# A change to a kernel

A Trainium2 kernel in Tile for eight cores. Each change is traced through the code before it is run; then its result is given, and at the end why.

## The inputs

From the reference program:

~~~python
kernel_name = 'mk_seq_preln_d1_jaxref_r8_046dd5'
~~~

The reference program's inputs, by name, type and shape, before any split over the cores:

~~~text
L0_attn_hidden_states: bfloat16 [8, 512, 256]
L0_attn_q_w: bfloat16 [2048, 256]
L0_attn_q_b: bfloat16 [2048]
L0_attn_k_w: bfloat16 [2048, 256]
L0_attn_k_b: bfloat16 [2048]
L0_attn_v_w: bfloat16 [2048, 256]
L0_attn_v_b: bfloat16 [2048]
L0_attn_a_w: bfloat16 [16, 256]
L0_attn_a_b: bfloat16 [16]
L0_attn_b_w: bfloat16 [16, 256]
L0_attn_b_b: bfloat16 [16]
L0_attn_og_w: bfloat16 [2048, 256]
L0_attn_o_w: bfloat16 [256, 2048]
L0_attn_o_b: bfloat16 [256]
L0_ffn_w_fc: bfloat16 [640, 256]
L0_ffn_w_proj: bfloat16 [256, 640]
~~~

## The kernel

This version passes the check below.

~~~python
import concourse.bass as bass
import concourse.tile as tile
from concourse import mybir
from concourse.masks import make_identity
F32 = mybir.dt.float32
BF16 = mybir.dt.bfloat16
AF = mybir.ActivationFunctionType
ALU = mybir.AluOpType
NH, D, H, L = 16, 128, 256, 512
NT = L // 128
HF = 640
NF = HF // 128
BLOCKS = [(0, 1), (2,), (3,)]
NB = len(BLOCKS)
LN_EPS = 1e-5
NORM_EPS2 = float(D) * 1e-24
def input_shard_spec():
    return {"L0_attn_hidden_states": (("core_a", "core_b", "hbm"), None, None)}
def kernel(tc, ins, outs):
    nc = tc.nc
    x_d = ins["L0_attn_hidden_states"][0]
    out_d = outs[0]
    import contextlib
    with contextlib.ExitStack() as es:
        cst = es.enter_context(tc.sbuf_pool(name="cst", bufs=1))
        wk = es.enter_context(tc.sbuf_pool(name="wk", bufs=4))
        ps = es.enter_context(tc.psum_pool(name="ps", bufs=4))
        dr = es.enter_context(tc.tile_pool(name="dr", bufs=1, space=bass.MemoryType.DRAM))
        def mm(shape, dtype=F32, name="mm"):
            return ps.tile(shape, dtype, tag="mm", name=name)
        def opb(c, shape, name="op"):
            return ps.tile(shape, F32, tag=f"op{c}", name=name, bufs=1)
        ET = mybir.EngineType
        es.enter_context(tc.manual_schedule(engines={ET.PE, ET.Activation, ET.DVE, ET.Pool, ET.SP}))
        xt = cst.tile([128, NT, H], BF16, name="xt")
        xv = x_d.rearrange("(t p) f -> p t f", p=128)
        nc.sync.dma_start(out=xt[:, 0:2, :], in_=xv[:, 0:2, :])
        nc.scalar.dma_start(out=xt[:, 2:4, :], in_=xv[:, 2:4, :])
        qkb_row = cst.tile([32, D], BF16, name="qkb_row")
        nc.scalar.dma_start(out=qkb_row[0:16, :], in_=ins["L0_attn_q_b"][:].rearrange("(h d) -> h d", d=D))
        nc.scalar.dma_start(out=qkb_row[16:32, :], in_=ins["L0_attn_k_b"][:].rearrange("(h d) -> h d", d=D))
        wT = {}
        for nm in ("q", "k", "v", "og"):
            wT[nm] = cst.tile([128, 2, NH * D], BF16, name=f"w{nm}T")
        bwT = cst.tile([128, 2, NH], BF16, name="bwT")
        owT = cst.tile([128, NH, H], BF16, name="owT")
        fcT = cst.tile([128, 2, HF], BF16, name="fcT")
        pjT = cst.tile([128, NF, H], BF16, name="pjT")
        vb = cst.tile([128, NH * D], BF16, name="vb")
        ob = cst.tile([128, H], BF16, name="ob")
        bb = cst.tile([128, NH], BF16, name="bb")
        def wload(nm, g):
            sl = slice(g * 512, (g + 1) * 512)
            nc.sync.dma_start_transpose(out=wT[nm][:, :, sl], in_=ins[f"L0_attn_{nm}_w"][sl, :])
        def wrest(nm):
            dst, src = {"ow": (owT, "L0_attn_o_w"), "fc": (fcT, "L0_ffn_w_fc"), "pj": (pjT, "L0_ffn_w_proj"),
                        "bw": (bwT, "L0_attn_b_w")}[nm]
            nc.sync.dma_start_transpose(out=dst[:], in_=ins[src][:, :])
        wload("q", 0)
        wload("k", 0)
        wrest("bw")
        nc.sync.dma_start(out=bb[:], in_=ins["L0_attn_b_b"][:].partition_broadcast(128))
        for g in range(1, 4):
            wload("q", g)
            wload("k", g)
        wload("v", 0)
        wload("og", 0)
        nc.sync.dma_start(out=vb[:], in_=ins["L0_attn_v_b"][:].partition_broadcast(128))
        nc.sync.dma_start(out=ob[:], in_=ins["L0_attn_o_b"][:].partition_broadcast(128))
        wrest("fc")
        wrest("pj")
        wrest("ow")
        late = [lambda: (wload("og", 1), wload("v", 1)), lambda: (wload("og", 2), wload("v", 2)),
                lambda: (wload("og", 3), wload("v", 3)), lambda: None]
        wz = cst.tile([128, 512], BF16, name="wz")
        nc.vector.memset(wz[:], 0.0)
        eps_t = cst.tile([128, 1], F32, name="eps_t")
        nc.vector.memset(eps_t[:], LN_EPS)
        ones_c = cst.tile([128, 1], BF16, name="ones_c")
        nc.vector.memset(ones_c[:], 1.0)
        ones_f = cst.tile([128, 128], F32, name="ones_f")
        nc.gpsimd.memset(ones_f[:], 1.0)
        ptz = [cst.tile([128, 8, 128], BF16, name=f"pt{i}") for i in range(2)]
        for one in ptz:
            nc.gpsimd.memset(one[:], 0.0)
        dummy = cst.tile([128, 1], F32, name="dummy")
        nc.scalar.activation(dummy[:], eps_t[:], AF.Sqrt)
        ident = cst.tile([128, 128], BF16, name="ident")
        make_identity(nc, ident[:])
        mask = cst.tile([128, 64], BF16, name="mask")
        nc.gpsimd.memset(mask[:], 1.0)
        for c in range(2):
            half = mask[c * 64:(c + 1) * 64, :]
            nc.gpsimd.affine_select(out=half, in_=half, compare_op=ALU.is_ge, fill=0.0, base=0,
                                    pattern=[[1, 64]], channel_multiplier=-1)
        def warm(n, cols=512):
            wps = mm([128, 512], name="warm")
            for _ in range(n):
                nc.tensor.matmul(wps[:, 0:cols], lhsT=wz[:, 0:128], rhs=wz[:, 0:cols], start=True, stop=True)
        warm(10)
        I32 = mybir.dt.int32
        def rsqrt_steps(eng, w, y, n, nm):
            ti = wk.tile([128, n], I32, name=f"nt{nm}", bufs=2)
            a = wk.tile([128, n], F32, name=f"na{nm}", bufs=2)
            eng.tensor_scalar(ti[:], w.bitcast(I32), 1, None, ALU.arith_shift_right)
            yield
            eng.tensor_scalar(y.bitcast(I32), ti[:], -1.0, 1597463007.0, ALU.mult, ALU.add)
            yield
            for _ in range(2):
                eng.tensor_tensor(a[:], y, y, ALU.mult)
                yield
                eng.scalar_tensor_tensor(a[:], a[:], -0.5, w, ALU.mult, ALU.mult)
                yield
                eng.scalar_tensor_tensor(y, a[:], 1.5, y, ALU.add, ALU.mult)
                yield
        def normalize(eng, dst, src, mean, rs):
            if eng == "act":
                nb = wk.tile([128, 1], F32, name="nb")
                nc.vector.scalar_tensor_tensor(nb[:], mean, -1.0, rs, ALU.mult, ALU.mult)
                nc.scalar.activation(dst, src, AF.Identity, scale=rs, bias=nb[:])
            else:
                eng.tensor_scalar(dst, src, mean, rs, ALU.subtract, ALU.mult)
        hsT = cst.tile([128, 2, L], BF16, name="hsT")
        mv1 = cst.tile([128, NT, 2], F32, name="mv1")
        rs1 = cst.tile([128, NT], F32, name="rs1")
        st1 = wk.tile([128, NT, 6], F32, name="st1", bufs=1)
        def stats(*ts):
            for t in ts:
                nc.vector.bn_stats(out=st1[:, t, :], in_=xt[:, t, :])
        def aggr(*ts):
            for t in ts:
                nc.vector.bn_aggr(out=mv1[:, t, :], in_=st1[:, t, :])
        def std(half):
            hl = slice(2 * half, 2 * half + 2)
            nc.scalar.activation(rs1[:, hl], mv1[:, hl, 1], AF.Sqrt, bias=eps_t[:])
        def rstd(half):
            hl = slice(2 * half, 2 * half + 2)
            nc.vector.reciprocal(rs1[:, hl], rs1[:, hl])
        def norm_T(t, copy):
            hs = wk.tile([128, H], BF16, name="hs1")
            normalize(nc.vector, hs[:], xt[:, t, :], mv1[:, t, 0:1], rs1[:, t:t + 1])
            tp = mm([128, 2, 128], BF16, name="tp1")
            for kb in range(2):
                nc.tensor.transpose(tp[:, kb, :], hs[:, kb * 128:(kb + 1) * 128], ident[:])
            copy(hsT[:, :, t * 128:(t + 1) * 128], tp[:])
        bps = opb(0, [128, 512], name="bps")[:].bitcast(BF16)[:, 0:32]
        nc.tensor.transpose(bps, qkb_row[:], ident[0:32, 0:32])
        qkb = cst.tile([128, 32], F32, name="qkb")
        stats(0, 1)
        aggr(0, 1)
        std(0)
        stats(2, 3)
        rstd(0)
        aggr(2, 3)
        std(1)
        norm_T(0, nc.scalar.copy)
        warm(1, 256)
        norm_T(1, nc.scalar.copy)
        rstd(1)
        warm(1, 256)
        norm_T(2, nc.scalar.copy)
        norm_T(3, nc.vector.tensor_copy)
        nc.vector.tensor_copy(qkb[:], bps)
        side = []
        pace = [1]
        def pull(n):
            for _ in range(n * pace[0]):
                ready = [one for one in side if not one[1]]
                for one in side:
                    one[1] = max(one[1] - 1, 0)
                for one in sorted(ready, key=lambda one: (one[2], one[3] == turn[0])):
                    try:
                        one[1] = next(one[0]) or 0
                        turn[0] += 1
                        one[3] = turn[0]
                        break
                    except StopIteration:
                        side.remove(one)
        turn = [1]
        def add(gen, rank=1):
            side.append([gen, 0, rank, 0])
        qT = cst.tile([128, NH, L], BF16, name="qT")
        kT = cst.tile([128, NH, L], BF16, name="kT")
        ssq = {}
        rn = cst.tile([128, 4, 2, 4, NT], F32, name="rn")
        rqd = dr.tile([64, 128], BF16, name="rqd")
        rqbc = cst.tile([128, NH, L], BF16, name="rqbc")
        sqs = {}
        K_ON_DVE = (0, 1, 2, 3, 5, 8, 11, 14)
        Q_SQ_DVE = (4, 7, 9, 12, 15)
        def qk_proj(h):
            for j, (nm, dst) in enumerate(zip("qk", (qT, kT))):
                p = (opb(j, [128, L], name="qk") if h % 3 == 2 else mm([128, L], name="qk"))[:]
                for kb in range(2):
                    nc.tensor.matmul(p, lhsT=wT[nm][:, kb, h * D:(h + 1) * D], rhs=hsT[:, kb, :],
                                     start=kb == 0, stop=kb == 1)
                bias = qkb[:, j * 16 + h:j * 16 + h + 1]
                if j == 1 and h in K_ON_DVE:
                    nc.vector.tensor_scalar(dst[:, h, :], p, bias, None, ALU.add)
                    pull(1)
                else:
                    nc.scalar.activation(dst[:, h, :], p, AF.Identity, bias=bias)
        def qk_sq(h):
            for j in (1, 0):
                dst = (qT, kT)[j]
                sq = wk.tile([128, L], BF16, name=f"sq{j}")
                eng = nc.gpsimd if j == 0 and h not in Q_SQ_DVE else nc.vector
                eng.tensor_tensor(sq[:], dst[:, h, :], dst[:, h, :], ALU.mult)
                if eng is nc.vector:
                    pull(1)
                sqs[h, j] = sq
        def qk_sums(h):
            if h % 4 == 0:
                ssq[h // 4] = ps.tile([128, 2, 4, NT], F32, name="ssq", tag="y", bufs=2)
            for j in (1, 0):
                sq = sqs.pop((h, j))
                for t in range(NT):
                    nc.tensor.matmul(ssq[h // 4][:, j, h % 4, t:t + 1], lhsT=sq[:, t * 128:(t + 1) * 128],
                                     rhs=ones_c[:], start=True, stop=True)
        bz = cst.tile([128, NT, NH], F32, name="bz")
        beta = cst.tile([128, NH, NT], F32, name="beta")
        rkb = cst.tile([128, NH, NT], F32, name="rkb")
        def norm_begin(g):
            w = wk.tile([128, 32], F32, name="nw", bufs=2)
            nc.vector.tensor_scalar(w[:], ssq[g][:].rearrange("p a h t -> p (a h t)"), NORM_EPS2, None,
                                    ALU.max)
            return w
        def norm_steps(g, w):
            y = rn[:, g, :, :, :].rearrange("p a h t -> p (a h t)")
            yield from rsqrt_steps(nc.vector, w[:], y, 32, "n")
            rqb = wk.tile([128, 16], BF16, name="rqb", bufs=2)
            nc.vector.tensor_copy(rqb[:], rn[:, g, 0, :, :].rearrange("p h t -> p (h t)"))
            nc.vector.tensor_tensor(rkb[:, g * 4:(g + 1) * 4, :], rn[:, g, 1, :, :],
                                    beta[:, g * 4:(g + 1) * 4, :], ALU.mult)
            yield 4
            rqp = mm([16, 128], BF16, name="rqp")
            nc.tensor.transpose(rqp[:], rqb[:], ident[:])
            yield 2
            rqs = wk.tile([16, 128], BF16, name="rqs", bufs=2)
            nc.vector.tensor_copy(rqs[:], rqp[:])
            nc.sync.dma_start(out=rqd[g * 16:(g + 1) * 16, :], in_=rqs[:])
            src = rqd[g * 16:(g + 1) * 16, :].rearrange("a b -> (a b)")
            nc.sync.dma_start(out=rqbc[:, g * 4:(g + 1) * 4, :].rearrange("p h l -> p (h l)"),
                              in_=src.partition_broadcast(128))
            late.pop(0)()
            yield
        def beta_logits():
            bp = mm([128, NT, NH], name="bp")
            for t in range(NT):
                for kb in range(2):
                    nc.tensor.matmul(bp[:, t, :], lhsT=hsT[:, kb, t * 128:(t + 1) * 128], rhs=bwT[:, kb, :],
                                     start=kb == 0, stop=kb == 1)
            nc.vector.tensor_tensor(bz[:], bp[:], bb[:].unsqueeze(1).to_broadcast([128, NT, NH]), ALU.add)
        def betas():
            nc.scalar.activation(beta[:].rearrange("p h t -> p t h"), bz[:], AF.Softplus)
        tern = {}
        fsc = cst.tile([128, 1], F32, name="fsc")
        def tern_steps(w, nm):
            wf = w[:].rearrange("p a b -> p (a b)")
            n = wf.shape[1]
            C = n // 5
            lo = cst.tile([128, n], BF16, name=f"lo{nm}")
            I16 = mybir.dt.int16
            nc.vector.tensor_scalar(lo[:].bitcast(I16), wf.bitcast(I16), 0x7FFF, None, ALU.bitwise_and)
            yield 3
            p = mm([128, 1], name=f"abp{nm}")
            for c in range(n // 128):
                nc.tensor.matmul(p[:], lhsT=lo[:, c * 128:(c + 1) * 128], rhs=ones_c[:], start=c == 0,
                                 stop=c == n // 128 - 1)
            yield 1
            s = cst.tile([128, 1], F32, name=f"abs{nm}")
            nc.vector.tensor_copy(s[:], p[:])
            yield 3
            p = mm([128, 1], name=f"abt{nm}")
            nc.tensor.matmul(p[:], lhsT=ones_f[:], rhs=s[:], start=True, stop=True)
            yield 1
            m = cst.tile([128, 1], F32, name=f"mean{nm}")
            nc.vector.tensor_scalar(m[:], p[:], 1.0 / (n * 128), 1e-5, ALU.mult, ALU.max)
            yield
            th = cst.tile([128, 2], F32, name=f"th{nm}")
            nc.vector.tensor_scalar(th[:, 0:1], m[:], 0.7, None, ALU.mult)
            nc.vector.tensor_scalar(th[:, 1:2], m[:], -0.7, None, ALU.mult)
            yield
            nc.vector.tensor_scalar(lo[:], wf, th[:, 1:2], None, ALU.is_lt)
            yield
            nc.vector.tensor_scalar(wf, wf, th[:, 0:1], None, ALU.is_gt)
            yield
            for c in range(5):
                cs = slice(c * C, (c + 1) * C)
                nc.gpsimd.tensor_tensor(wf[:, cs], wf[:, cs], lo[:, cs], ALU.subtract)
                yield
            tern[nm] = m
        def tern_all():
            yield from tern_steps(fcT, "fc")
            yield from tern_steps(pjT, "pj")
            nc.vector.tensor_tensor(fsc[:], tern["fc"][:], tern["fc"][:], ALU.mult)
            nc.vector.tensor_tensor(fsc[:], fsc[:], tern["pj"][:], ALU.mult)
            yield
        x1 = cst.tile([128, NT, H], F32, name="x1")
        fin = cst.tile([128, NT, H], BF16, name="fin")
        hs2T = cst.tile([128, 2, L], BF16, name="hs2T")
        items = []
        for b, tl in enumerate(BLOCKS):
            n = 8 // len(tl)
            items += [(b, list(range(h, h + n)), tl) for h in range(0, NH, n)]
        nj = len(items)
        vs, scs, pts, grs, ops, gos, ys = {}, {}, {}, {}, {}, {}, {}
        def v_piece(J, i):
            b, hl, tl = items[J]
            t = tl[i % len(tl)]
            h0 = hl[0] if len(tl) == 2 else hl[4 * i]
            p = opb(i, [128, 512], name="v")
            for kb in range(2):
                nc.tensor.matmul(p[:], lhsT=hsT[:, kb, t * 128:(t + 1) * 128],
                                 rhs=wT["v"][:, kb, h0 * D:h0 * D + 512], start=kb == 0, stop=kb == 1)
            v = wk.tile([128, 512], BF16, name="v_sb", bufs=4)
            nc.vector.tensor_tensor(v[:], p[:], vb[:, h0 * D:h0 * D + 512], ALU.add)
            for hh in range(4):
                vs[J, h0 + hh, t] = v[:, hh * D:(hh + 1) * D]
        def pairs(J):
            b, hl, tl = items[J]
            return [(h, t) for h in hl for t in tl]
        def stage_s(J):
            sp = mm([128, 8, 64], name="S")
            for n, (h, t) in enumerate(pairs(J)):
                for c in range(2):
                    tk = slice(t * 128 + c * 64, t * 128 + c * 64 + 64)
                    nc.tensor.matmul(sp[c * 64:(c + 1) * 64, n, :], lhsT=kT[:, h, tk], rhs=qT[:, h, tk],
                                     start=True, stop=True, skip_group_check=True)
            scs[J] = sp, wk.tile([128, 8, 64], BF16, name="sc", bufs=2)
        def stage_sc(J, pr):
            sp, sc = scs[J]
            for n, (h, t) in list(enumerate(pairs(J)))[pr * 4:pr * 4 + 4]:
                nc.scalar.activation(sc[:, n, :], sp[:, n, :], AF.Copy, scale=rkb[:, h, t:t + 1])
        def stage_pt(J):
            sc = scs.pop(J)[1]
            for c in range(2):
                cs = slice(c * 64, (c + 1) * 64)
                eng = nc.vector
                eng.tensor_tensor(ptz[J % 2][cs, :, cs], sc[cs, :, :],
                                  mask[cs, :].unsqueeze(1).to_broadcast([64, 8, 64]), ALU.mult)
                pull(1)
        def stage_pv(J):
            op = [opb(c, [128, 4, 128]) for c in range(2)]
            for n, (h, t) in enumerate(pairs(J)):
                nc.tensor.matmul(op[n // 4][:, n % 4, :], lhsT=vs[J, h, t], rhs=ptz[J % 2][:, n, :], start=True,
                                 stop=True)
            ops[J] = op
        def stage_og(J, pr):
            b, hl, tl = items[J]
            hl = hl[pr * len(hl) // 2:(pr + 1) * len(hl) // 2]
            tok = slice(tl[0] * 128, (tl[-1] + 1) * 128)
            N = len(tl) * 128
            p = mm([128, len(hl), N], name="og")
            for n, h in enumerate(hl):
                for kb in range(2):
                    nc.tensor.matmul(p[:, n, :], lhsT=wT["og"][:, kb, h * D:(h + 1) * D], rhs=hsT[:, kb, tok],
                                     start=kb == 0, stop=kb == 1)
            gs = wk.tile([128, len(hl), N], BF16, name=f"gs{len(tl)}", bufs=3)
            nc.scalar.activation(gs[:], p[:], AF.Silu)
            if pr == 0:
                grs[J] = wk.tile([128, 8, 128], BF16, name="gr", bufs=3)
            gr = grs[J][:, pr * 4:pr * 4 + 4, :].rearrange("p n i -> p (n i)")
            nc.gpsimd.tensor_tensor(gr.rearrange("p (h l) -> p h l", l=N), gs[:], rqbc[:, hl[0]:hl[-1] + 1, tok],
                                    ALU.mult)
        def stage_go(J, half):
            if half == 0:
                gos[J] = wk.tile([128, 8, 128], BF16, name="go", bufs=2)
            sl = slice(half * 4, half * 4 + 4)
            nc.vector.tensor_tensor(gos[J][:, sl, :], ops[J][half][:], grs[J][:, sl, :], ALU.mult)
        def stage_y(J, half):
            b, hl, tl = items[J]
            go = gos[J]
            if b not in ys:
                ys[b] = ps.tile([128, len(tl), H], F32, name="y", tag="y", bufs=2)
                for i, t in enumerate(tl):
                    nc.tensor.matmul(ys[b][:, i, :], lhsT=ident[:], rhs=xt[:, t, :], start=i == 0, stop=False,
                                     skip_group_check=True)
                    nc.tensor.matmul(ys[b][:, i, :], lhsT=ident[:], rhs=ob[:], start=False, stop=False,
                                     skip_group_check=True)
            for n, (h, t) in list(enumerate(pairs(J)))[half * 4:half * 4 + 4]:
                nc.tensor.matmul(ys[b][:, tl.index(t), :], lhsT=go[:, n, :],
                                 rhs=owT[:, h, :], start=False, stop=h == NH - 1, skip_group_check=True)
        every = [cst.tile([128, nt, 8, H], BF16, name=f"every{b}")
                 for b, nt in enumerate(map(len, BLOCKS))]
        def send(b, i):
            t = BLOCKS[b][i]
            cc.remote_dma_broadcast_einops(every[b][:, i, :, :], fin[:, t, :], remote_sem=cc.sems[t],
                                           repeat="R p f -> S p R f")
            cc.wait_inc(cc.sems[t], 16, acquire=[every[b][:, i, :, :]])
            nc.sync.dma_start(out=out_d[:, t * 128:(t + 1) * 128, :].rearrange("r p f -> p r f"),
                              in_=every[b][:, i, :, :])
        def ffn_steps(b, last):
            t0 = BLOCKS[b][0]
            tiles = range(len(BLOCKS[b]))
            nt = len(tiles)
            N = nt * 128
            c0 = (t0 + tiles[0]) * 128
            mv = wk.tile([128, nt, 2], F32, name="mv2", bufs=2)
            rs = wk.tile([128, nt], F32, name="rs2", bufs=2)
            for n, i in enumerate(tiles):
                st = wk.tile([128, 6], F32, name="st2", bufs=2)
                nc.vector.bn_stats(out=st[:], in_=ys[b][:, i, :])
                yield
                nc.vector.bn_aggr(out=mv[:, n, :], in_=st[:])
                if last:
                    nc.scalar.activation(rs[:, n:n + 1], mv[:, n, 1:2], AF.Sqrt, bias=eps_t[:])
            yield
            if last:
                nc.vector.reciprocal(rs[:], rs[:])
                yield
            else:
                w = wk.tile([128, nt], F32, name="lw", bufs=2)
                nc.vector.tensor_scalar(w[:], mv[:, :, 1], LN_EPS, None, ALU.add)
                yield
                yield from rsqrt_steps(nc.vector, w[:], rs[:], nt, "l")
                yield 1
            hss = []
            for n, i in enumerate(tiles):
                hs = wk.tile([128, H], BF16, name="hs2")
                normalize(nc.vector if last else "act", hs[:], ys[b][:, i, :], mv[:, n, 0:1], rs[:, n:n + 1])
                hss.append(hs)
                yield
            if last:
                warm(3)
            else:
                yield 6
            for n, i in enumerate(tiles):
                t = t0 + i
                tp = mm([128, 2, 128], BF16, name="tp2")
                for kb in range(2):
                    nc.tensor.transpose(tp[:, kb, :], hss[n][:, kb * 128:(kb + 1) * 128], ident[:])
                if last:
                    nc.scalar.copy(hs2T[:, :, t * 128:(t + 1) * 128], tp[:])
                else:
                    yield 1
                    nc.vector.tensor_copy(hs2T[:, :, t * 128:(t + 1) * 128], tp[:])
                nc.scalar.copy(x1[:, t, :], ys[b][:, i, :])
                yield
            if not last:
                yield 2
            f = wk.tile([128, NF, N], BF16, name="f", bufs=2)
            for c in range(NF):
                fp = mm([128, N], name="fc")
                for kb in range(2):
                    nc.tensor.matmul(fp[:], lhsT=fcT[:, kb, c * 128:(c + 1) * 128],
                                     rhs=hs2T[:, kb, c0:c0 + N], start=kb == 0, stop=kb == 1)
                r = wk.tile([128, N], BF16, name="r")
                nc.scalar.activation(r[:], fp[:], AF.Relu)
                if not last:
                    yield 2
                nc.vector.tensor_tensor(f[:, c, :], r[:], r[:], ALU.mult)
                yield
            if not last:
                yield 2
            for n, i in enumerate(tiles):
                t = t0 + i
                pp = mm([128, H], name="pj")
                for c in range(NF):
                    nc.tensor.matmul(pp[:], lhsT=f[:, c, n * 128:(n + 1) * 128], rhs=pjT[:, c, :],
                                     start=c == 0, stop=c == NF - 1)
                yield 0 if last else 2
                nc.vector.scalar_tensor_tensor(fin[:, t, :], pp[:], fsc[:], x1[:, t, :], ALU.mult, ALU.add)
                send(b, i)
                yield
        for h in range(NH + 2):
            if h < NH:
                qk_proj(h)
            if 1 <= h <= NH:
                qk_sq(h - 1)
            if h >= 2:
                qk_sums(h - 2)
                if (h - 2) % 4 == 3:
                    add(norm_steps((h - 2) // 4, norm_begin((h - 2) // 4)), 0)
            if h == 2:
                beta_logits()
            if h == 4:
                betas()
            if h == 8:
                nc.scalar.activation(dummy[:], eps_t[:], AF.Silu)
                add(tern_all())
            if h == NH - 4:
                v_piece(0, 0)
            if h == NH - 3:
                v_piece(0, 1)
            if h == NH - 2:
                stage_og(0, 0)
            if h == NH - 1:
                stage_s(0)
                stage_sc(0, 0)
                stage_sc(0, 1)
                stage_og(0, 1)
            if h == NH:
                stage_pt(0)
                stage_og(1, 0)
            pull(2)
        stage_og(1, 1)
        for J in range(nj):
            b = items[J][0]
            more = J + 1 < nj
            ahead = J + 2 < nj
            if more:
                stage_s(J + 1)
                stage_sc(J + 1, 0)
            stage_pv(J)
            stage_go(J, 0)
            pull(2)
            stage_go(J, 1)
            pull(1)
            if ahead:
                stage_og(J + 2, 0)
            if more:
                stage_sc(J + 1, 1)
            if ahead:
                stage_og(J + 2, 1)
                pull(1)
            if more:
                v_piece(J + 1, 0)
                pull(2)
                stage_pt(J + 1)
                pull(1)
                stage_y(J, 0)
                pull(2)
                v_piece(J + 1, 1)
                pull(2)
                stage_y(J, 1)
            else:
                nc.scalar.activation(dummy[:], eps_t[:], AF.Sqrt)
                stage_y(J, 0)
                stage_y(J, 1)
                warm(2)
            pull(3)
            if items[J][1][-1] == NH - 1 and more:
                if b == 0:
                    assert not late
                    cc = es.enter_context(tc.collective(replica_groups=[list(range(8))],
                                                        shared_outs=[e[:] for e in every], sems=NT))
                add(ffn_steps(b, False), b)
                pace[0] = 2
        add(ffn_steps(NB - 1, True), NB)
        pull(10000)
~~~

## The check

Each version is built for the chip and then run in the instruction-level simulator with its race detector on. The run must end, and the outputs must be finite and agree with the reference within bounds. A version can fail by a data race, a semaphore race, a deadlock, NaN or inf, wrong values, a read of memory that it has not written, or a refusal by the build. The simulator fills memory that was never written with NaN and refuses most reads of bytes that still belong to an earlier tile. Tile gives a tile its slot at its first write; tiles of one tag take their slots in the order in which the code first writes them, while other ready work may be reordered; a deadlock over slots is found when the kernel is built.

## Change 1, to the kernel above

~~~diff
--- before.py
+++ after.py
@@ -76,6 +76,8 @@
         nc.vector.memset(wz[:], 0.0)
         eps_t = cst.tile([128, 1], F32, name="eps_t")
         nc.vector.memset(eps_t[:], LN_EPS)
+        mhalf = cst.tile([128, 2], F32, name="mhalf")
+        nc.gpsimd.memset(mhalf[:], -0.5)
         ones_c = cst.tile([128, 1], BF16, name="ones_c")
         nc.vector.memset(ones_c[:], 1.0)
         ones_f = cst.tile([128, 128], F32, name="ones_f")
@@ -113,6 +115,11 @@
                 yield
                 eng.scalar_tensor_tensor(y, a[:], 1.5, y, ALU.add, ALU.mult)
                 yield
+        def rsqrt_pool(dst, src, eps):
+            n = src.shape[-1]
+            w = wk.tile([128, n], F32, name=f"rw{n}")
+            nc.gpsimd.tensor_scalar(w[:], src, eps, None, ALU.add)
+            nc.gpsimd.tensor_tensor(dst, w[:], mhalf[:, 0:n], ALU.pow)
         def normalize(eng, dst, src, mean, rs):
             if eng == "act":
                 nb = wk.tile([128, 1], F32, name="nb")
@@ -390,79 +397,76 @@
             cc.wait_inc(cc.sems[t], 16, acquire=[every[b][:, i, :, :]])
             nc.sync.dma_start(out=out_d[:, t * 128:(t + 1) * 128, :].rearrange("r p f -> p r f"),
                               in_=every[b][:, i, :, :])
-        def ffn_steps(b, last):
-            t0 = BLOCKS[b][0]
-            tiles = range(len(BLOCKS[b]))
-            nt = len(tiles)
-            N = nt * 128
-            c0 = (t0 + tiles[0]) * 128
+        ff = {}
+        def ffn_ln(b, last=False):
+            nt = len(BLOCKS[b])
             mv = wk.tile([128, nt, 2], F32, name="mv2", bufs=2)
             rs = wk.tile([128, nt], F32, name="rs2", bufs=2)
-            for n, i in enumerate(tiles):
+            for i in range(nt):
                 st = wk.tile([128, 6], F32, name="st2", bufs=2)
                 nc.vector.bn_stats(out=st[:], in_=ys[b][:, i, :])
-                yield
-                nc.vector.bn_aggr(out=mv[:, n, :], in_=st[:])
-                if last:
-                    nc.scalar.activation(rs[:, n:n + 1], mv[:, n, 1:2], AF.Sqrt, bias=eps_t[:])
-            yield
+                nc.vector.bn_aggr(out=mv[:, i, :], in_=st[:])
             if last:
+                nc.scalar.activation(rs[:], mv[:, :, 1], AF.Sqrt, bias=eps_t[:])
                 nc.vector.reciprocal(rs[:], rs[:])
-                yield
             else:
-                w = wk.tile([128, nt], F32, name="lw", bufs=2)
-                nc.vector.tensor_scalar(w[:], mv[:, :, 1], LN_EPS, None, ALU.add)
-                yield
-                yield from rsqrt_steps(nc.vector, w[:], rs[:], nt, "l")
-                yield 1
-            hss = []
-            for n, i in enumerate(tiles):
-                hs = wk.tile([128, H], BF16, name="hs2")
-                normalize(nc.vector if last else "act", hs[:], ys[b][:, i, :], mv[:, n, 0:1], rs[:, n:n + 1])
-                hss.append(hs)
-                yield
-            if last:
-                warm(3)
-            else:
-                yield 6
-            for n, i in enumerate(tiles):
-                t = t0 + i
-                tp = mm([128, 2, 128], BF16, name="tp2")
-                for kb in range(2):
-                    nc.tensor.transpose(tp[:, kb, :], hss[n][:, kb * 128:(kb + 1) * 128], ident[:])
-                if last:
-                    nc.scalar.copy(hs2T[:, :, t * 128:(t + 1) * 128], tp[:])
-                else:
-                    yield 1
-                    nc.vector.tensor_copy(hs2T[:, :, t * 128:(t + 1) * 128], tp[:])
-                nc.scalar.copy(x1[:, t, :], ys[b][:, i, :])
-                yield
-            if not last:
-                yield 2
-            f = wk.tile([128, NF, N], BF16, name="f", bufs=2)
-            for c in range(NF):
+                rsqrt_pool(rs[:], mv[:, :, 1], LN_EPS)
+            N = nt * 128
+            ff[b] = dict(mv=mv, rs=rs, hs={}, tp={}, f=wk.tile([128, NF, N], BF16, name=f"f{nt}", bufs=1))
+        def ffn_hs(b, i, eng):
+            hs = wk.tile([128, H], BF16, name="hs2")
+            normalize(eng, hs[:], ys[b][:, i, :], ff[b]["mv"][:, i, 0:1], ff[b]["rs"][:, i:i + 1])
+            ff[b]["hs"][i] = hs
+        def ffn_tp(b, i):
+            tp = mm([128, 2, 128], BF16, name="tp2")
+            for kb in range(2):
+                nc.tensor.transpose(tp[:, kb, :], ff[b]["hs"][i][:, kb * 128:(kb + 1) * 128], ident[:])
+            ff[b]["tp"][i] = tp
+        def ffn_tc(b, i, copy):
+            t = BLOCKS[b][i]
+            copy(hs2T[:, :, t * 128:(t + 1) * 128], ff[b]["tp"][i][:])
+        def ffn_x1(b, i):
+            nc.scalar.copy(x1[:, BLOCKS[b][i], :], ys[b][:, i, :])
+        def ffn_fc(b, *cs):
+            N = len(BLOCKS[b]) * 128
+            c0 = BLOCKS[b][0] * 128
+            for c in cs:
                 fp = mm([128, N], name="fc")
                 for kb in range(2):
                     nc.tensor.matmul(fp[:], lhsT=fcT[:, kb, c * 128:(c + 1) * 128],
                                      rhs=hs2T[:, kb, c0:c0 + N], start=kb == 0, stop=kb == 1)
-                r = wk.tile([128, N], BF16, name="r")
+                r = wk.tile([128, N], BF16, name=f"r{N}")
                 nc.scalar.activation(r[:], fp[:], AF.Relu)
-                if not last:
-                    yield 2
-                nc.vector.tensor_tensor(f[:, c, :], r[:], r[:], ALU.mult)
-                yield
-            if not last:
-                yield 2
-            for n, i in enumerate(tiles):
-                t = t0 + i
-                pp = mm([128, H], name="pj")
-                for c in range(NF):
-                    nc.tensor.matmul(pp[:], lhsT=f[:, c, n * 128:(n + 1) * 128], rhs=pjT[:, c, :],
-                                     start=c == 0, stop=c == NF - 1)
-                yield 0 if last else 2
-                nc.vector.scalar_tensor_tensor(fin[:, t, :], pp[:], fsc[:], x1[:, t, :], ALU.mult, ALU.add)
-                send(b, i)
-                yield
+                nc.vector.tensor_tensor(ff[b]["f"][:, c, :], r[:], r[:], ALU.mult)
+        def ffn_pj(b, i):
+            t = BLOCKS[b][i]
+            pp = mm([128, H], name="pj")
+            for c in range(NF):
+                nc.tensor.matmul(pp[:], lhsT=ff[b]["f"][:, c, i * 128:(i + 1) * 128], rhs=pjT[:, c, :],
+                                 start=c == 0, stop=c == NF - 1)
+            nc.vector.scalar_tensor_tensor(fin[:, t, :], pp[:], fsc[:], x1[:, t, :], ALU.mult, ALU.add)
+            send(b, i)
+        DV, AC = nc.vector.tensor_copy, nc.scalar.copy
+        plan = {
+            (4, 0): lambda: ffn_ln(0),
+            (4, 2): lambda: ffn_hs(0, 0, nc.vector),
+            (4, 3): lambda: ffn_hs(0, 1, "act"),
+            (4, 5): lambda: (ffn_tp(0, 0), ffn_tp(0, 1), ffn_tc(0, 0, DV), ffn_tc(0, 1, DV)),
+            (4, 6): lambda: (ffn_x1(0, 0), ffn_x1(0, 1)),
+            (4, 7): lambda: ffn_fc(0, 0),
+            (5, 1): lambda: ffn_fc(0, 1),
+            (5, 2): lambda: ffn_fc(0, 2),
+            (5, 3): lambda: ffn_fc(0, 3),
+            (5, 4): lambda: ffn_fc(0, 4),
+            (5, 6): lambda: ffn_pj(0, 0),
+            (5, 7): lambda: ffn_pj(0, 1),
+            (6, 0): lambda: ffn_ln(1),
+            (6, 4): lambda: ffn_hs(1, 0, "act"),
+            (6, 5): lambda: (ffn_tp(1, 0), ffn_tc(1, 0, DV), ffn_x1(1, 0)),
+            (6, 6): lambda: ffn_fc(1, 0, 1),
+            (6, 7): lambda: ffn_fc(1, 2, 3, 4),
+            (7, 1): lambda: ffn_pj(1, 0),
+        }
         for h in range(NH + 2):
             if h < NH:
                 qk_proj(h)
@@ -499,43 +503,50 @@
             b = items[J][0]
             more = J + 1 < nj
             ahead = J + 2 < nj
+            def slot(k, n):
+                plan.get((J, k), lambda: None)()
+                pull(n)
             if more:
                 stage_s(J + 1)
                 stage_sc(J + 1, 0)
+            slot(0, 0)
             stage_pv(J)
             stage_go(J, 0)
-            pull(2)
             stage_go(J, 1)
-            pull(1)
+            slot(1, 2)
             if ahead:
                 stage_og(J + 2, 0)
             if more:
                 stage_sc(J + 1, 1)
+            slot(2, 0)
             if ahead:
                 stage_og(J + 2, 1)
-                pull(1)
+            slot(3, 1)
             if more:
                 v_piece(J + 1, 0)
-                pull(2)
+                slot(4, 2)
                 stage_pt(J + 1)
+                slot(5, 1)
+                stage_y(J, 0)
+                slot(6, 2)
+                v_piece(J + 1, 1)
                 pull(1)
-                stage_y(J, 0)
-                pull(2)
-                v_piece(J + 1, 1)
-                pull(2)
-                stage_y(J, 1)
             else:
                 nc.scalar.activation(dummy[:], eps_t[:], AF.Sqrt)
                 stage_y(J, 0)
-                stage_y(J, 1)
-                warm(2)
-            pull(3)
-            if items[J][1][-1] == NH - 1 and more:
-                if b == 0:
-                    assert not late
-                    cc = es.enter_context(tc.collective(replica_groups=[list(range(8))],
-                                                        shared_outs=[e[:] for e in every], sems=NT))
-                add(ffn_steps(b, False), b)
-                pace[0] = 2
-        add(ffn_steps(NB - 1, True), NB)
-        pull(10000)
+            stage_y(J, 1)
+            slot(7, 2)
+            if J == 3:
+                pull(1000)
+                assert not late and not side
+                cc = es.enter_context(tc.collective(replica_groups=[list(range(8))],
+                                                    shared_outs=[e[:] for e in every], sems=NT))
+        b = NB - 1
+        ffn_ln(b, True)
+        warm(3)
+        ffn_hs(b, 0, nc.vector)
+        ffn_tp(b, 0)
+        ffn_tc(b, 0, AC)
+        ffn_fc(b, *range(NF))
+        ffn_x1(b, 0)
+        ffn_pj(b, 0)
~~~

### Trace

**Step 1. Hunks in order.**
- `mhalf`: new [128,2] F32 tile in `cst`, Pool memset to -0.5.
- `rsqrt_pool`: new Pool helper, tags `rw2`/`rw1`, writing `rs` from `mv`.
- `ffn_steps` is split into plain functions `ffn_ln` … `ffn_pj`. Tags `f`, `r` become `f2`/`f1` (one buffer) and `r256`/`r128`; `lw` goes. A `plan` dict keys them by (J, slot).
- Loop over J: the `pull` calls become `slot(k, n)` with other counts and places. The collective opens after J = 3, following `pull(1000)`. `pace` stays 1. The last block runs in straight code.

**Step 2. Is the Pool code legal?** `nc.gpsimd.tensor_scalar(w[:], src, eps, ...)` reads `mv[:, :, 1]`, SBUF fp32, and `pow` reads `w` and `mhalf[:, 0:n]`, with n = 2 or 1. No operand is in PSUM, which the Trainium skill's GPSIMD page forbids to that engine. `mhalf` is written before use. The Trainium skill does not say whether Pool carries out `pow`; nothing printed refuses it.

**Step 3. Space.** Before, `f` took 2×2560 B at its largest size and `r` 4×512 B. Now `f2` + `f1` take 2560 + 1280 B, and `r256` + `r128` take 4×512 + 4×256 B. The sum does not grow apart from a few padded small tiles.

**Step 4. `y` slots.** `ys[0]` is first written at J = 0, `ys[1]` at J = 4, `ys[2]` at J = 6, with two slots. The last read of `ys[0]` is `ffn_x1(0, 1)` at (4,6), issued before `stage_y(6, 0)`. `ffn_ln(0)` at (4,0) follows `stage_y(3, 1)`, and `ffn_ln(1)` at (6,0) follows `stage_y(5, 1)`. No cycle.

**Step 5. `mm` slots.** At J = 4 the S tile of item 5 is open from `stage_s(5)` to `stage_sc(5, 1)`; one `og` tile comes between. At (4,5) two `tp2` tiles are open and both are copied in the same lambda. Never more than four are open, so the PE order holds.

**Step 6. Do the fewer pulls still issue the side work before its readers?** The engines are under `manual_schedule`, so Python order fixes which write a read sees. `stage_og(J, pr)` reads `rqbc[:, hl[0]:hl[-1] + 1, tok]`. Those bytes have one writer, the DMA near the end of `norm_steps(g)`.

Steps of `norm_steps`: `rsqrt_steps` yields 2 + 3 + 3 = 8 times; the 9th `next` ends at `yield 4`; the 10th at `yield 2`; the 11th issues the DMA to `rqbc`. In `pull`, `ready` is taken before the decrement, so `yield 4` set at pull p makes p+5 the next turn, and `yield 2` set at q makes q+3. Undisturbed: 9th at pull 9, 10th at 14, 11th at 17.

**Step 7. Disturbance between generators.** Equal ranks are sorted by `one[3] == turn[0]`, so the one that ran last goes second.
- g0, added at h = 5. Pulls: 2 (h5), 3 (h6), 3 (h7), 5 (h8), 1 (h9, `qk_sq(8)`) = 14 before g1 is added. g0 takes its 10th step at 14 and its 11th at 17. g1 runs at g0's pulls 15 and 16, then loses 17.
- g1 therefore has steps 9, 10, 11 at its own pulls 10, 15, 18. Its pulls: 2 (h9), 4 (h10), 4 (h11), 3 (h12), 2 (h13 `qk_sq(12)`) = 15 before g2. g2 runs at g1's 16 and 17 and loses 18.
- g2: also 10, 15, 18. Pulls: 2 (h13), 4 (h14), 3 (h15), 6 (h16: two from `qk_sq(15)`, two from `stage_pt(0)`, two at the end) = 15 before g3 is added at h = 17. g3 runs at the two pulls of h = 17, and loses its third to g2's 11th step.
- A generator that ends costs nothing: after `StopIteration` the `for` goes on to the next one.

So g3 issues its `rqbc` DMA, for heads 12 to 15, at its own pull 18.

**Step 8. Pulls available to g3 in the new code.**
- h = 17: `pull(2)` → 2.
- J = 0: `slot(1, 2)` 2, `slot(3, 1)` 1, `slot(4, 2)` 2, `stage_pt(1)` 2, `slot(5, 1)` 1, `slot(6, 2)` 2, `pull(1)` 1, `slot(7, 2)` 2 = 13 → 15.
- J = 1: `slot(0, 0)` 0, `slot(1, 2)` 2 → 17.
- Then `stage_og(3, 0)`; `slot(2, 0)` pulls nothing; then `stage_og(3, 1)`.
- Only now `slot(3, 1)` → 18.

Item 3 is block 0, heads [12, 13, 14, 15]. `stage_og(3, 0)` reads `rqbc[:, 12:14, 0:256]` and `stage_og(3, 1)` reads `rqbc[:, 14:16, 0:256]`, both ahead of the only write of those bytes. In the old code the count was 2 + 16 at the end of J = 0, and 21 by the same reader, so pull 18 came first.

**Step 9. Could another write cover it?** `rqbc` is a `cst` tile with one buffer and no memset. g0 to g2 fill heads 0–3, 4–7, 8–11 only. The tile has its slot already, so the read addresses real SBUF bytes that nothing has written, which the simulator holds as NaN. The later DMA is merely ordered behind the reads.

**Step 10. The neighbouring readers.** `stage_og(2, 0)` at J = 0 needs heads 8 and 9: g2's 18th pull is the first of J = 0's `slot(1, 2)`, one call ahead of it. That same step issues the `late` loads of `og` and `v` group 3, so the weights for item 3 are in place. `rkb` for g3 is written at its 9th step, pull 10, before `stage_sc(3, 0)` at J = 2. Only `rqbc` is late.

**Step 11. Remaining places.** `pull(1000)` at J = 3 empties `side`, and all four `late` entries are popped, so the assertion holds. `tern_all` finishes there, before `ffn_fc(0, 0)` at (4,7). The last block's order is `ffn_ln`, `ffn_hs`, `ffn_tp`, `ffn_tc`, `ffn_fc`, `ffn_x1`, `ffn_pj`, each after its producer. `send` comes after `cc` exists.

**Step 12. Weighing.** One fault stands, on every schedule: Pool's multiply in `stage_og(3, 0)` is expected to read the part of `rqbc` for heads 12 and 13 before its DMA is issued. It would show as a read of never-written memory; NaN in `gr` is the same fault seen later. The residual doubt is a miscount by one pull and whether the report names the read or the NaN.

Verdict before the run: it reads memory that it has not written, or goes out of bounds (chance of passing: 8 in 100).

### Result

The version read memory that it had not written, or went out of bounds.

~~~text
concourse.bass_interp.WorkerFailure: Worker process crashed during simulation: 1 (exit code 1), 2 (exit code 1), 3 (exit code 1), 4 (exit code 1), 5 (exit code 1), 6 (exit code 1), 7 (exit code 1), 8 (exit code 1)
Worker 1 raised RuntimeError: Attempt to read data for sbuf tensor rqbc_229 (id: 41) accessed memory that's uninitialized
(The other workers' errors are in this exception's `raised`, and on stderr.)
~~~

## Trying a fix

Steps 8 and 9 found it: the uninitialized `rqbc_229` is `rqbc`, heads 12 and 13, read by `stage_og(3, 0)` after 17 pulls while its DMA comes at pull 18. `slot(1, 2)` replaced three pulls; a third is needed there, ahead of that reader.

~~~diff
--- before.py
+++ after.py
@@ -514,5 +514,5 @@
             stage_go(J, 0)
             stage_go(J, 1)
-            slot(1, 2)
+            slot(1, 3)
             if ahead:
                 stage_og(J + 2, 0)
~~~

J = 0 now gives 14 pulls, so g3 stands at 16; the second of the three pulls in J = 1 issues its DMA before `stage_og(3, 0)`, with one to spare. Earlier groups keep their order. Side work moves slightly forward, but `mm` tiles in flight stay within four by count. The main remaining risk is a fault hidden until now, such as Pool's `pow` or the rewritten feed-forward code, which the stopped run may not have reached. Chance of passing: 84 in 100.

The patched version passed the check.

The run confirms that a third pull ahead of `stage_og(J + 2, 0)` is enough. The patched version was not run on a chip. It is a cure: the DMA is issued before its reader. It gives up the change's lower pull count at that place, and keeps the rest. By count, one more pull at `pull(1)` or `slot(7, 2)` would also do; neither was run. The reader's name comes from the code, not the message.

## Why change 1 failed

The rule is Tile's: a read depends only on writes already issued in code order, and a DMA issued later is ordered behind the read. Nothing in the code ties a generator's step to its reader except the number of pulls made in between. In the first kernel 21 pulls before that reader protected these lines, three more than the 18 needed. A chip would be harmed: the gate would multiply by whatever SBUF held, giving wrong outputs.

The trace in hindsight. Step 8 decided it, resting on the counts of steps 6 and 7; on a recount all three hold. One remark in step 11 is inexact, without effect on the verdict: `pull(1000)` does not finish `tern_all`. Counted in pulls since the fourth `norm_steps` was added, its last instructions are issued at pull 41, the end of J = 2 in the failing version, and it leaves `side` at pull 42. In the patched version both fall inside J = 2, so `side` is already empty at `pull(1000)`. The result settles the doubts of step 12: the count was not off by a pull, and the report names the read, not a NaN. The patched version also settles that the build and simulator accept `pow` on Pool, left open in step 2; on a chip that is not run. No second fault showed.

To carry over. Where a generator advanced by counted pulls issues a write, and a change moves or lowers those pulls, lengthens the steps before the write or moves a reader forward, count from its `add` to the step holding the write, with yield delays and lost turns, and compare with the pulls made before the first reader.
